# Gated linear-attention layer with feed-forward branch over sixteen sequences

A Trainium2 kernel in raw Bass, and a series of changes to it. Each change is traced through the code, then its result is given.

The kernel runs five engine programs, SP, GpSimd, PE, ACT and DVE, that are ordered only by semaphores. In the preparation SP loads 27 weight chunks through eight staging slots, ACT copies all but `comb` into the F32R tensors `whi` and `wwhole`, and DVE writes the low parts or tests whether the F32R copy is exact. The test's flag chooses between resident weights and weights streamed again by SP in every half. Sixteen sequences then pass in two halves of 256 tokens each: PE accumulates in the PSUM banks `fb[0..3]` and `ab[0..3]`, and ACT and DVE take the results out into SBUF. Each `Signal` counts a fixed number of increments per half, so a wait names the half and the step within it.

## The inputs

The reference program's inputs, by name, type and shape:

~~~text
L0_attn_hidden_states: float32 [16, 512, 256]
L0_attn_up_w: float32 [512, 256]
L0_attn_gate_w: float32 [512, 256]
L0_attn_conv_w: float32 [512, 4]
L0_attn_conv_b: float32 [512]
L0_attn_q_w: float32 [64, 512]
L0_attn_k_w: float32 [64, 512]
L0_attn_g_w: float32 [64, 512]
L0_attn_g_b: float32 [64]
L0_attn_tau_w: float32 [64, 512]
L0_attn_tau_b: float32 [64]
L0_attn_ig_w1: float32 [16, 512]
L0_attn_ig_w2: float32 [512, 16]
L0_attn_ig_b2: float32 [512]
L0_attn_residual_weight: float32 [512]
L0_attn_norm_weight: float32 [512]
L0_attn_down_w: float32 [256, 512]
L0_ffn_w1_w: float32 [1024, 256]
L0_ffn_w1_s: float32 [1024]
L0_ffn_w2_w: float32 [1024, 256]
L0_ffn_w2_s: float32 [1024]
L0_ffn_h1_w: float32 [1024, 1024]
L0_ffn_h1_s: float32 [1024]
L0_ffn_h2_w: float32 [1024, 1024]
L0_ffn_h2_s: float32 [1024]
L0_ffn_w3_w: float32 [256, 1024]
L0_ffn_w3_s: float32 [256]
~~~

## The kernel

This version passes the check below. Parts that the changes do not touch are left out, as marked.

~~~python
from contextlib import ExitStack
import concourse.bass as bass
import numpy as np
from concourse import mybir
F32 = mybir.dt.float32
F32R = mybir.dt.float32r
ALU = mybir.AluOpType
ACT = mybir.ActivationFunctionType
P = 128
B, T, H = 16, 512, 256
DI, K, R, W = 512, 64, 16, 4
F = 1024
CH = 128
NC = 2
N = CH * NC
HALVES = T // N
HB, DB, FB = H // P, DI // P, F // P
LEVELS = 7
UP = CH // 2
MOVING = 3 * CH // 2
STEP = (32, 8, 2)
EPS = 1e-5
KEPS2 = 1e-24
STAGE = 1024
SLOTS = 8
LOG_DEG = 10
CHUNKS = (["up"] + [f"w1{k}" for k in range(2)] + [f"w2{k}" for k in range(2)] + ["gate", "proj"]
          + [f"h1{k}" for k in range(5)] + ["comb"] + [f"h1{k}" for k in range(5, 8)] + ["down"]
          + [f"h2{k}" for k in range(8)] + ["w30", "w31"])
Z = 2 * R
ZB = 3 * Z
ZK = ZB + 2
COMB = CHUNKS.index("comb")
SPLIT = {"up": 0, "gate": 1, "proj": 2, "down": 3}
LOADS = [(n, m) for n in ("w1", "h1", "h2") for m in range(FB)] + [("w3", 0), ("w3", 1)]
WHOLE = {n: i for i, n in enumerate(c for c in CHUNKS if c not in SPLIT and c != "comb")}
def log1p_ratio():
    e = (np.cos(np.pi * (np.arange(400) + 0.5) / 400) + 1) / 2
    c = np.polynomial.Chebyshev.fit(e, np.log1p(e) / e, LOG_DEG, domain=[0, 1])
    return [float(x) for x in c.convert(kind=np.polynomial.Polynomial).coef]
class Signal:
    def __init__(self, sem, per_half, primed=0):
        self.sem, self.n, self.primed = sem, per_half, primed
    def at(self, half, k=None):
        seq, place = half
        k = self.n if k is None else k
        return seq * (HALVES * self.n) + (place * self.n + k + self.primed)
class SeqSignal:
    def __init__(self, sem, per_seq):
        self.sem, self.n = sem, per_seq
    def at(self, seq, k=None):
        return seq * self.n + (self.n if k is None else k)
def layer_program(nc, x, stage_w, ig1t, ig2t, convw, convb, projb, resw, normw, s1, s2, sh1, sh2, s3, ident,
                  masks, out):
    ctx = ExitStack()
    with ctx:
        def sb(name, shape, dt=F32):
            return ctx.enter_context(nc.sbuf_tensor(name, shape, dt))
        def sig(name, per_half, primed=0):
            return Signal(ctx.enter_context(nc.semaphore(name)), per_half, primed)
        def seq_sig(name, per_seq):
            return SeqSignal(ctx.enter_context(nc.semaphore(name)), per_seq)
        def sem(name):
            return ctx.enter_context(nc.semaphore(name))
        def at_same_place(name, shape, dt, place):
            return nc.alloc_sbuf_tensor_at(name, shape, dt, offset=place)
        def next_place():
            return -(-nc.sbuf_base // 32) * 32
        def lie_off(blocks):
            gap = (wwhole_place + 64 * blocks - next_place()) % 512
            if gap:
                sb(f"gap{next_place()}", [P, gap // 4])
# ... lines 73 to 86 left out
        sh1_s, sh2_s = sb("sh1_s", [P, FB]), sb("sh2_s", [P, FB])
        s3_s = sb("s3_s", [P, H])
        ident_s = sb("ident_s", [P, P])
        pair_mask = sb("pair_mask", [P, UP])
        in_block = [sb(f"in_block{m}", [P, CH // m]) for m in (2, 8, 32)]
        sub_block = [sb(f"sub_block{m}", [P, 4]) for m in (2, 8)]
        ones = sb("ones", [P, CH])
        minus_half = sb("minus_half", [P, NC])
        stream = at_same_place("stream", [P, 2, STAGE], F32, wwhole_place)
        inexact = sb("inexact", [P, len(WHOLE)])
        inexact_sum = sb("inexact_sum", [P, 1])
        general = sb("general", [1, 1], mybir.dt.int32)
        xin = sb("xin", [P, HALVES, NC, H])
        lie_off(7)
        xnth, xntl = sb("xnth", [P, HB, N], F32R), sb("xntl", [P, HB, N], F32R)
        hid0h, hid0l = sb("hid0h", [P, FB, N], F32R), sb("hid0l", [P, FB, N], F32R)
        hid1_place = next_place()
        hid1h, hid1l = sb("hid1h", [P, FB, N], F32R), sb("hid1l", [P, FB, N], F32R)
        stage_more = at_same_place("stage_more", [P, 2, STAGE], F32, hid1_place)
# ... lines 106 to 142 left out
        fb = [ctx.enter_context(nc.psum_tensor(f"fb{i}", [P, 512], F32)) for i in range(4)]
        abx = ctx.enter_context(nc.psum_tensor("ab", [P, 4, 512], F32))
# ... lines 145 to 187 left out
        G_ABS = 2 * NC + 1
        G_POLY = G_ABS + LOG_DEG + 2
# ... lines 190 to 194 left out
        CONSTS = [(ig1w, ig1t), (ig2raw[ZB:ZB + 1, :], ig2t[R:R + 1, :]), (ig2raw[ZB + 1:ZK, :], ig2t[R:R + 1, :]), (convw_s, convw), (convb_s, convb), (projb_s, projb), (resw_s, resw),
                  (normw_s, normw), (s1_s, s1), (s2_s, s2), (sh1_s, sh1), (sh2_s, sh2), (s3_s, s3), (ident_s, ident),
                  (pair_mask, masks[:, LEVELS - 1, :])] + [(ig2raw[i * R:(i + 1) * R, :], ig2t[0:R, :]) for i in range(6)]
        def stage_slot(n):
            return (sgate[:].rearrange("p d t -> p (d t)"), shift[:].rearrange("p d t -> p (d t)"),
                    v[:].rearrange("p c d -> p (c d)"), raw[:].rearrange("p a b t -> p (a b t)"), stage_more[:, 0, :], stage_more[:, 1, :],
                    mixed[:], small[:, 0:STAGE])[n % SLOTS]
        def rows(c):
            return slice(c * K, (c + 1) * K)
        kx, qs = t3[rows(1), :], small[rows(0), UP + 4 * CH:UP + 6 * CH].rearrange("p (c t) -> p c t", c=NC)
        def later(ap, m, r):
            return ap.rearrange("p (s t) -> p s t", t=4 * m)[:, :, (r + 1) * m:]
        def streamed(ap, m, r):
            first, n = (0, 3, 5)[r] * CH // 4, (3 - r) * CH // 4
            return ap[..., first:first + n].rearrange("p (s t) -> p s t" if len(ap.shape) == 2 else "p c (s t) -> p c s t", t=(3 - r) * m)
        def rounds(engine):
            return nc.Fori(0, B - 1, engines=[engine.engine], hint_back_edge=True)
        block = ctx.enter_context(nc.Block())
        @block.sync
        def _(sp):
            sp.sem_inc(x_out[1], 16)
            loaded = 0
            for n in range(len(CHUNKS)):
                if n >= SLOTS:
                    sp.wait_ge(prep_act, n - SLOTS + 1)
                    sp.wait_ge(prep_dve, n - SLOTS + 1)
                sp.dma_start(stage_slot(n), stage_w[n]).then_inc(stage_in[n % SLOTS], 16)
                if n == 0:
                    sp.dma_start(xin[:, 0, :, :], x[0]).then_inc(x_in[0], 16)
                for dst, src in CONSTS[loaded:loaded + (1 if n < 4 else 2)] if n else []:
                    sp.dma_start(dst[:], src).then_inc(const_in, 16)
                    loaded += 1
            assert loaded == len(CONSTS)
            def load_weights(me, i):
                seq, p = me
                name, m = LOADS[i]
                if i < 2:
                    sp.wait_ge(w3_mm.sem, w3_mm.at((seq, p - 1)))
                else:
                    used, m_used = LOADS[i - 2]
                    mm = {"w1": l1_mm, "h1": h1_mm, "h2": h2_mm}[used]
                    sp.wait_ge(mm.sem, mm.at(me, m_used + 1))
                if name == "w3":
                    src, dst = stage_w[CHUNKS.index(f"w3{m}")], stream[:, i % 2, :]
                else:
                    first, n = CHUNKS.index(name + "0"), 4 if name == "w1" else FB
                    src = stage_w[first:first + n, :, m * P:(m + 1) * P].rearrange("k p o -> p k o")
                    dst = stream[:, i % 2, 0:n * P].rearrange("p (k o) -> p k o", k=n)
                sp.dma_start(dst, src).then_inc(stream_in[i % 2], 16)
            def half(seq, p, last, exact):
                me = (seq, p)
                if not (last and p == HALVES - 1):
                    if p == 0:
                        sp.wait_ge(x_out[1], seq * 16 + 16)
                        sp.dma_start(xin[:, 1, :, :], x[seq * HALVES + 1]).then_inc(x_in[1], 16)
                    else:
                        sp.wait_ge(x_out[0], seq * 16 + 16)
                        sp.dma_start(xin[:, 0, :, :], x[seq * HALVES + HALVES]).then_inc(x_in[0], 16)
                if not exact:
                    for i in range(len(LOADS)):
                        load_weights(me, i)
                sp.wait_ge(fin_d.sem, fin_d.at(me))
                sp.dma_start(out[seq * HALVES + p], xin[:, p, :, :]).then_inc(x_out[p], 16)
            def sequences(exact):
                with rounds(sp) as seq:
                    for p in range(HALVES):
                        half(seq, p, False, exact)
                for p in range(HALVES):
                    half(B - 1, p, True, exact)
            sp.wait_ge(flag_dve, 2)
            inexact_weights = sp.value_load(general[0:1, 0:1])
            with sp.If(inexact_weights == 0):
                sequences(True)
            with sp.Else():
                sequences(False)
            sp.wait_ge(x_out[0], B * 16)
            sp.wait_ge(x_out[1], B * 16 + 16)
        @block.gpsimd
        def _(pool):
            pool.memset(minus_half[:], -0.5).then_inc(prep_pool, 1)
            pool.memset(ones[:], 1.0).then_inc(prep_pool, 1)
            pool.memset(xbuf[:], 0.0).then_inc(prep_pool, 1)
            pool.memset(later_k[:], 1.0).then_inc(prep_pool, 1)
            pool.wait_ge(prep_pool, 1)
            def normalise(me):
                pool.wait_ge(var_d.sem, var_d.at(me))
                pool.tensor_tensor(rstd[:], varp[:], minus_half[:], ALU.pow).then_inc(rstd_d.sem, 1)
            def half(seq, p, last):
                me = (seq, p)
                pool.wait_ge(qk_ev.sem, qk_ev.at(me, 2 * NC))
                pool.tensor_tensor(k_sq[:], k_s, k_s, ALU.mult).then_inc(ksq_d.sem, 1)
                pool.wait_ge(ss_d.sem, ss_d.at(me))
                pool.tensor_tensor(rkn[:], ssk[:], minus_half[:], ALU.pow).then_inc(rkn_d.sem, 1)
                if not (last and p == HALVES - 1):
                    normalise(me)
                pool.wait_ge(msq_d.sem, msq_d.at(me))
                pool.tensor_tensor(rms[:], msq[:], minus_half[:], ALU.pow).then_inc(rms_d.sem, 1)
            normalise((0, -1))
            with rounds(pool) as seq:
                for p in range(HALVES):
                    half(seq, p, False)
            for p in range(HALVES):
                half(B - 1, p, True)
        @block.tensor
        def _(pe):
            def wide(o, pairs, start=True, stop=True):
                for i, (a, b) in enumerate(pairs):
                    mm = pe.matmul(o, a, b, start=start and i == 0, stop=stop and i == len(pairs) - 1)
                return mm
            def three(whi_b, wlo_b, ah, al):
                return [(whi_b, ah), (whi_b, al), (wlo_b, ah)]
            def split_w(name, k, lo, hi, width):
                i = SPLIT[name]
                return whi[:, i, k * width + lo:k * width + hi], wlo[:, i, k * width + lo:k * width + hi]
            def ffn_weight(exact, name, k, m):
                if exact:
                    return (wwhole[:, WHOLE[f"w3{k // 4}"], (k % 4) * H:(k % 4 + 1) * H] if name == "w3" else
                            wwhole[:, WHOLE[f"{name}{k}"], m * P:(m + 1) * P])
                if name == "w3":
                    return stream[:, LOADS.index((name, k // 4)) % 2, (k % 4) * H:(k % 4 + 1) * H]
                if name == "w2":
                    name, k = "w1", HB + k
                return stream[:, LOADS.index((name, m)) % 2, k * P:(k + 1) * P]
            def loaded(exact, me, name, m):
                if not exact:
                    seq, p = me
                    i = LOADS.index((name, m))
                    per_half = len(LOADS) // 2
                    pe.wait_ge(stream_in[i % 2], seq * (16 * HALVES * per_half) + 16 * (p * per_half + i // 2 + 1))
            def parts(exact, *aps):
                return aps if exact else tuple(a.bitcast(F32) for a in aps)
            up, w10 = whi[:, SPLIT["up"], :], wwhole[:, WHOLE["w10"], :]
            def plain(bank, count):
                for i in range(count):
                    w, t = i // 2 % 6 * P, i % 2 * N
                    pe.matmul(fb[bank][:, 0:N], up[:, w:w + P], w10[:, t:t + N], start=(i == 0), stop=(i == count - 1))
            pe.wait_ge(prep_act, CHUNKS.index("w10") + 1)
            plain(3, 34)
            pe.wait_ge(const_in, 16 * len(CONSTS))
            pe.wait_ge(stage_in[COMB % SLOTS], 16 * (COMB // SLOTS + 1))
            for h in range(HB):
                for d in range(DB):
                    mm = pe.matmul(ab[0][:, h * R:(h + 1) * R], stage_slot(COMB)[:, d * H + h * P:d * H + (h + 1) * P],
                                   ig1w[:, d, :], start=(d == 0), stop=(d == DB - 1))
            mm.then_inc(prep_pe, 1)
            def ln_transpose(me, first=False):
                pe.wait_ge(xn_d.sem, xn_d.at(me))
                if not first and me[1] == 0:
                    pe.wait_ge(kd_lo.sem, kd_lo.at(me[0]))
                for h in range(HB):
                    for c in range(NC):
                        mm = pe.transpose(ab[2][:, h * N + c * CH:h * N + (c + 1) * CH], xn[:, c, h * P:(h + 1) * P], ident_s[:])
                mm.then_inc(ln_mm.sem, 1)
            ln_transpose((0, -1), True)
            plain(2, 96)
            def half(seq, p, last, exact):
                me, prev = (seq, p), (seq, p - 1)
                xh, xl = xnth, xntl
                pe.wait_ge(ln_hi.sem, ln_hi.at(prev))
                pe.wait_ge(ln_lo.sem, ln_lo.at(prev))
                both = [combs[:, k, :, :].rearrange("p a r -> p (a r)") for k in range(HB)]
                pe.matmul(ab[2][0:Z, 0:N], both[0], xh[:, 0, :], start=True, stop=False)
                for k in range(HB):
                    pe.matmul(ab[2][0:R, 0:N], combs[:, k, 0, :], xl[:, k, :], start=False, stop=False)
                pe.matmul(ab[2][0:Z, 0:N], both[1], xh[:, 1, :], start=False, stop=True).then_inc(z_mm.sem, 1)
                for b in range(2):
                    pe.wait_ge(o_d.sem, o_d.at(prev, b + 1))
# ... lines 362 to 367 left out
                def layer1(m):
                    if m in (0, 2):
                        pe.wait_ge(fin_d.sem, fin_d.at(prev, m // 2 + 1))
                    elif m == 1:
                        pe.wait_ge(msq_d.sem, msq_d.at(prev))
                    elif m >= 4:
                        pe.wait_ge(l1_d.sem, l1_d.at(me, m - 3))
                    loaded(exact, me, "w1", m)
                    for j, w in enumerate(("w1", "w2")):
                        pairs = []
                        for k in range(HB):
                            wb = ffn_weight(exact, w, k, m)
                            pairs += [(wb, a) for a in parts(exact, xh[:, k, :], xl[:, k, :])]
                        mm = wide(fb[m % 4][:, j * N:(j + 1) * N], pairs)
                    mm.then_inc(l1_mm.sem, 1)
                def gate(b):
                    if b == 0:
                        pe.wait_ge(z_lo.sem, z_lo.at(me))
                    else:
                        pe.wait_ge(fin_d.sem, fin_d.at(prev))
# ... lines 388 to 397 left out
                def input_gate(c):
                    if c == 1:
                        pe.wait_ge(gate_ev.sem, gate_ev.at(me))
                    pe.wait_ge(z_lo.sem, z_lo.at(me))
                    pe.matmul(ab[2 + c][:], zs[:, c * CH:(c + 1) * CH], ig2s[:], start=True, stop=True).then_inc(ig_mm.sem, 1)
                for m in range(4, FB):
                    if m == FB - 2:
# ... lines 405 to 422 left out
                mm.then_inc(pr_mm.sem, 1)
                def hidden_first(name, ih, il, done, in_hi, in_lo, outs=2):
                    for m in range(outs):
                        loaded(exact, me, name, m)
                    for k in range(FB):
                        if k % 2 == 0:
                            pe.wait_ge(in_hi.sem, in_hi.at(me, k // 2 + 1))
                            pe.wait_ge(in_lo.sem, in_lo.at(me, k // 2 + 1))
                        for m in range(outs):
                            wb = ffn_weight(exact, name, k, m)
                            mm = wide(fb[m // 2][:, (m % 2) * N:(m % 2 + 1) * N], [(wb, a) for a in parts(exact, ih[:, k, :], il[:, k, :])],
                                      start=(k == 0 and m % 2 == 0), stop=(k == FB - 1 and m % 2 == 1))
                            if k == FB - 1:
                                mm.then_inc(done.sem, 1)
                def hidden(name, b, ih, il, done):
                    for m in (2 * b, 2 * b + 1):
                        loaded(exact, me, name, m)
                        for k in range(FB):
                            wb = ffn_weight(exact, name, k, m)
                            mm = wide(fb[b][:, (m % 2) * N:(m % 2 + 1) * N],
                                      [(wb, a) for a in parts(exact, ih[:, k, :], il[:, k, :])], start=(k == 0), stop=(k == FB - 1))
                        mm.then_inc(done.sem, 1)
# ... lines 445 to 458 left out
                pe.wait_ge(qd_d.sem, qd_d.at(me))
                pe.matmul(ab[3][:, 0:CH], kx, t1[rows(1), :], start=True, stop=True).then_inc(dg_mm.sem, 1)
                pe.wait_ge(v_d.sem, v_d.at(me))
                pe.wait_ge(levq_d.sem, levq_d.at(me))
# ... lines 463 to 470 left out
                def state_update():
                    pe.wait_ge(kd_hi.sem, kd_hi.at(seq))
                    pe.wait_ge(kd_lo.sem, kd_lo.at(seq))
                    pe.wait_ge(vhi_d.sem, vhi_d.at(me))
                    pe.wait_ge(vlo_d.sem, vlo_d.at(me))
                    pe.wait_ge(cross_lo.sem, cross_lo.at(me))
                    pe.wait_ge(att_d.sem, att_d.at(me, 9))
                    hi_lo = [kd[:, c, :, :].rearrange("p a k -> p (a k)") for c in range(NC)]
                    pe.matmul(ab[3][:], hi_lo[0], vh[:, 0, :], start=True, stop=False)
                    for c in range(NC):
                        pe.matmul(ab[3][rows(0), :], kd[:, c, 0, :], vl[:, c, :], start=False, stop=False)
                    pe.matmul(ab[3][:], hi_lo[1], vh[:, 1, :], start=False, stop=True).then_inc(su_mm.sem, 1)
                def outputs():
                    pe.wait_ge(vhi_d.sem, vhi_d.at(me))
                    pe.wait_ge(vlo_d.sem, vlo_d.at(me))
                    pe.wait_ge(mask_d.sem, mask_d.at(me))
                    pe.wait_ge(cross_lo.sem, cross_lo.at(me))
                    pe.wait_ge(att_d.sem, att_d.at(me))
                    pe.wait_ge(att_sc.sem, att_sc.at(me))
                    pe.wait_ge(att_hi.sem, att_hi.at(me))
                    pe.wait_ge(att_lo.sem, att_lo.at(me))
                    if p == 1:
                        pe.wait_ge(st_lo.sem, st_lo.at(seq))
                        pe.wait_ge(q_lo.sem, q_lo.at(seq))
                    out_block = [(ab[d // 2][:, (d % 2) * N:(d % 2 + 1) * N], slice(d * P, (d + 1) * P)) for d in range(DB)]
                    for d, (o, cols) in enumerate(out_block):
                        first = [(vh[:, 0, cols], atth[:]), (vh[:, 0, cols], attl[:]), (vl[:, 0, cols], atth[:])]
                        if p == 1:
                            first += [(stateh[:, cols], qhl), (statel[:, cols], qhl)]
                        wide(o, first, start=(d % 2 == 0), stop=False)
                    for d, (o, cols) in enumerate(out_block):
                        mm = pe.matmul(o[:, CH:N], v[:, 1, cols], att[:, 1, :], start=False, stop=(d % 2 == 1))
                        if d % 2 == 1:
                            mm.then_inc(ot_mm.sem, 1)
                for b in range(4):
                    pe.wait_ge(gelu1_d.sem, gelu1_d.at(me, 2 * b + 2))
                    if b == 0 and exact:
                        pe.wait_ge(gelu1_d.sem, gelu1_d.at(me, 4))
                        hidden_first("h2", hid1h, hid1l, h2_mm, hid1_hi, hid1_lo, 4)
                    elif b == 0:
                        hidden_first("h2", hid1h, hid1l, h2_mm, hid1_hi, hid1_lo)
                    elif b > 1 or not exact:
                        hidden("h2", b, hid1h, hid1l, h2_mm)
                    if b == 2:
                        if p == 0:
                            state_update()
                        outputs()
                        if not (last and p == HALVES - 1):
                            ln_transpose(me)
                for k in range(FB):
                    if k % 2 == 0:
                        pe.wait_ge(hid2_hi.sem, hid2_hi.at(me, k // 2 + 1))
                        pe.wait_ge(hid2_lo.sem, hid2_lo.at(me, k // 2 + 1))
                    if k == 0:
                        pe.wait_ge(gelu2_d.sem, gelu2_d.at(me, 6))
                    if k % 4 == 0:
                        loaded(exact, me, "w3", k // 4)
                    wb = ffn_weight(exact, "w3", k, None)
# ... lines 529 to 549 left out
                mm.then_inc(rs_mm.sem, 1)
            def sequences(exact):
                with rounds(pe) as seq:
                    for p in range(HALVES):
                        half(seq, p, False, exact)
                for p in range(HALVES):
                    half(B - 1, p, True, exact)
            pe.wait_ge(prep_pool, 4)
            pe.wait_ge(flag_dve, 1)
            pe.matmul(fb[0][0:1, 0:1], inexact_sum[:], ones[:, 0:1], start=True, stop=True).then_inc(flag_pe, 1)
            pe.wait_ge(flag_dve, 2)
            inexact_weights = pe.value_load(general[0:1, 0:1])
# ... lines 562 to 566 left out
        def _(act):
            def ln_high(me):
                act.wait_ge(ln_mm.sem, ln_mm.at(me))
                if me[1] >= 0:
                    act.wait_ge(l1_mm.sem, l1_mm.at(me))
                act.activation(xnth[:], ab[2][:].rearrange("p (h t) -> p h t", h=HB), ACT.Copy).then_inc(ln_hi.sem, 1)
            for n, name in enumerate(CHUNKS):
                if name == "comb":
                    act.wait_ge(const_in, 16 * len(CONSTS))
                    act.wait_ge(prep_pe, 1)
                    act.activation(combs[:, :, 0, :], ab[0][:, 0:HB * R].rearrange("p (h r) -> p h r", h=HB), ACT.Copy).then_inc(prep_act, 1)
                    continue
                if n == COMB + 6:
                    ln_high((0, -1))
                act.wait_ge(stage_in[n % SLOTS], 16 * (n // SLOTS + 1))
                if name == "down":
                    for d in range(DB):
                        mul = act.activation(whi[:, SPLIT[name], d * H:(d + 1) * H], stage_slot(n)[:, d * H:(d + 1) * H], ACT.Copy,
                                             scale=normw_s[:, d:d + 1])
                    mul.then_inc(prep_act, 1)
                elif name in SPLIT:
                    act.activation(whi[:, SPLIT[name], :], stage_slot(n), ACT.Copy).then_inc(prep_act, 1)
                else:
                    act.activation(wwhole[:, WHOLE[name], :], stage_slot(n), ACT.Copy).then_inc(prep_act, 1)
            def half(seq, p, last):
                me, prev = (seq, p), (seq, p - 1)
                act.preload_act_table_set("silu_and_others")
                for b in range(2):
                    act.wait_ge(up_mm.sem, up_mm.at(me, b + 1))
                    if b == 0:
                        act.wait_ge(halo_d.sem, halo_d.at(prev))
                    act.activation(xbuf[:, 2 * b:2 * b + 2, W - 1:], ab[b][:].rearrange("p (d t) -> p d t", d=2), ACT.Copy).then_inc(x_ev.sem, 1)
# ... lines 599 to 603 left out
                for part in (0, 2):
                    act.activation(zs[Z * part:Z * (part + 1), :], ab[2][0:Z, 0:N], ACT.Copy).then_inc(z_ev.sem, 1)
                def high(src, dst, b, done):
                    act.activation(dst[:, 2 * b:2 * b + 2, :], src, ACT.Copy).then_inc(done.sem, 1)
                def silu(m):
                    if m == 0:
# ... lines 610 to 613 left out
                    if m >= 4:
                        act.wait_ge(l1_d.sem, l1_d.at(me, m - 3))
                    act.activation(silu1[:, m % 4, :], fb[m % 4][:, 0:N], ACT.Silu, scale=s1_s[:, m:m + 1]).then_inc(silu_d.sem, 1)
                def hid0(b):
                    act.wait_ge(l1_d.sem, l1_d.at(me, 2 * b + 2))
                    high(raw[:, b % 2, :, :], hid0h, b, hid0_hi)
                def gate(b):
                    act.wait_ge(gate_mm.sem, gate_mm.at(me, b + 1))
                    act.activation(sgate[:, 2 * b:2 * b + 2, :], ab[2 + b][:].rearrange("p (d t) -> p d t", d=2), ACT.Silu).then_inc(gate_ev.sem, 1)
                def input_gate(c):
                    act.wait_ge(ig_mm.sem, ig_mm.at(me, c + 1))
                    act.activation(tanhv[:, c, :], ab[2 + c][:], ACT.Tanh, scale=0.5).then_inc(tanh_d.sem, 1)
# ... lines 626 to 677 left out
                act.preload_act_table_set("gelu_and_others")
                def gelu(mm, scales, dst, b, done, done_hi, free):
                    act.wait_ge(mm.sem, mm.at(me, 2 * b + 2))
                    if free is not None:
# ... lines 682 to 714 left out
                if p == 0:
                    act.wait_ge(st_sum.sem, st_sum.at(seq))
                    act.activation(stateh[rows(0), :], state, ACT.Copy)
                    act.activation(stateh[rows(1), :], state, ACT.Copy).then_inc(st_hi.sem, 1)
            act.wait_ge(prep_dve, len(CHUNKS))
            with rounds(act) as seq:
                for p in range(HALVES):
# ... lines 722 to 725 left out
        def _(dve):
            poly = log1p_ratio()
            for s in (o_d, fin_d, msq_d, halo_d, w3_mm):
                dve.sem_inc(s.sem, s.primed)
            def low(dst, src, hi):
                return dve.tensor_tensor(dst, src, hi.bitcast(F32), ALU.subtract)
            def statistics(me):
                seq, p = me
                if p == -1:
                    nxt = 0
                    dve.wait_ge(x_in[0], 16)
                else:
                    nxt = 1 - p
                    dve.wait_ge(x_in[nxt], seq * 16 + (16 if p == 0 else 32))
                for c in range(NC):
                    dve.bn_stats(stats[:, c, :], xin[:, nxt, c, :]).then_inc(stat_d.sem, 1)
            def variances(me):
                for c in range(NC):
                    ag = dve.bn_aggr(mv[:, c, :], stats[:, c, :])
                ag.then_inc(stat_d.sem, 1)
                dve.wait_ge(stat_d.sem, stat_d.at(me, 3))
                dve.tensor_scalar(varp[:], mv[:, :, 1], EPS, None, ALU.add).then_inc(var_d.sem, 1)
# ... lines 748 to 754 left out
            def ln_low(me):
                dve.wait_ge(ln_hi.sem, ln_hi.at(me))
                low(xntl[:], ab[2][:].rearrange("p (h t) -> p h t", h=HB), xnth[:]).then_inc(ln_lo.sem, 1)
            flags = hid0l[:].rearrange("p (a f) t -> p a (f t)", a=2)
            for n, name in enumerate(CHUNKS):
                if name == "comb":
                    dve.wait_ge(const_in, 16 * len(CONSTS))
                    dve.wait_ge(prep_pe, 1)
                    dve.wait_ge(prep_act, n + 1)
                    for blocks, m in zip(in_block, (2, 8, 32)):
                        red = dve.tensor_reduce(blocks[:], ident_s[:].rearrange("p (g r) -> p g r", r=m), mybir.AxisListType.X, ALU.add)
# ... lines 766 to 776 left out
                    dve.tensor_scalar(projb_half[:], projb_s[:], 0.5, None, ALU.mult)
                    low(combs[:, :, 1, :], ab[0][:, 0:HB * R].rearrange("p (h r) -> p h r", h=HB), combs[:, :, 0, :]).then_inc(prep_dve, 1)
                    statistics((0, -1))
                    continue
# ... lines 781 to 785 left out
                elif n == COMB + 8:
                    ln_low((0, -1))
                dve.wait_ge(stage_in[n % SLOTS], 16 * (n // SLOTS + 1))
                dve.wait_ge(prep_act, n + 1)
                if name in SPLIT:
                    if name == "down":
                        for d in range(DB):
                            t = slice(d * H, (d + 1) * H)
                            st = dve.scalar_tensor_tensor(wlo[:, SPLIT[name], t], stage_slot(n)[:, t], normw_s[:, d:d + 1],
                                                          whi[:, SPLIT[name], t].bitcast(F32), ALU.mult, ALU.subtract)
                        st.then_inc(prep_dve, 1)
                    else:
                        low(wlo[:, SPLIT[name], :], stage_slot(n), whi[:, SPLIT[name], :]).then_inc(prep_dve, 1)
                else:
                    if n > 1:
                        dve.wait_ge(prep_dve, n - 1)
                    dve.scalar_tensor_tensor(flags[:, n % 2, :], stage_slot(n), 1.0, wwhole[:, WHOLE[name], :].bitcast(F32), ALU.mult,
                                             ALU.not_equal, accum_out=inexact[:, WHOLE[name]:WHOLE[name] + 1]).then_inc(prep_dve, 1)
            dve.wait_ge(prep_dve, len(CHUNKS))
            dve.tensor_reduce(inexact_sum[:], inexact[:], mybir.AxisListType.X, ALU.add).then_inc(flag_dve, 1)
            dve.wait_ge(flag_pe, 1)
            dve.tensor_copy(general[:], fb[0][0:1, 0:1]).then_inc(flag_dve, 1)
            def half(seq, p, last):
                me, prev = (seq, p), (seq, p - 1)
                def layer1(m):
                    if m >= 4:
                        dve.wait_ge(hid0_lo.sem, hid0_lo.at(me, m // 2 - 1))
                    dve.wait_ge(silu_d.sem, silu_d.at(me, m + 1))
                    dve.scalar_tensor_tensor(raw[:, (m // 2) % 2, m % 2, :], fb[m % 4][:, N:2 * N], s2_s[:, m:m + 1],
                                             silu1[:, m % 4, :], ALU.mult, ALU.mult).then_inc(l1_d.sem, 1)
                def hid0(b):
                    dve.wait_ge(hid0_hi.sem, hid0_hi.at(me, b + 1))
                    low(hid0l[:, 2 * b:2 * b + 2, :], raw[:, b % 2, :, :], hid0h[:, 2 * b:2 * b + 2, :]).then_inc(hid0_lo.sem, 1)
                def conv(j):
                    for d in range(DB):
                        if j == 1:
                            dve.wait_ge(tap0.sem, tap0.at(me, d + 1))
                        else:
                            dve.wait_ge(conv_d.sem, conv_d.at(me, (j - 2) * DB + d + 1))
                        dve.scalar_tensor_tensor(shift[:, d, :], xbuf[:, d, j:j + N], convw_s[:, d, j:j + 1], shift[:, d, :],
                                                 ALU.mult, ALU.add).then_inc(conv_d.sem, 1)
                conv(1)
                dve.wait_ge(z_ev.sem, z_ev.at(me))
                low(zs[Z:2 * Z, :], ab[2][0:Z, 0:N], zs[0:Z, :]).then_inc(z_lo.sem, 1)
                conv(2)
                layer1(0)
                layer1(1)
                conv(3)
                layer1(2)
                layer1(3)
                hid0(0)
                layer1(4)
                dve.wait_ge(shift_hi.sem, shift_hi.at(me))
                low(partl[:], shift[:], parth[:]).then_inc(shift_lo.sem, 1)
                layer1(5)
                hid0(1)
# ... lines 842 to 846 left out
                def done(ins):
                    step[0] += 1
                    ins.then_inc(gs.sem, 1)
                def need(k):
                    dve.wait_ge(gs.sem, gs.at(me, k))
# ... lines 852 to 907 left out
                two = bsum.rearrange("p (u two) -> p u two", two=2)
                dve.tensor_tensor(lev_1, two[:, :, 1], two[:, :, 0], ALU.subtract).then_inc(levarg_d.sem, 1)
                dve.wait_ge(it_d.sem, it_d.at(me))
                dve.wait_ge(qk_ev.sem, qk_ev.at(me))
# ... lines 912 to 926 left out
                for i in (1, 2):
                    for r in range(3):
                        dve.tensor_tensor(streamed(lev_q[i], STEP[i], r), streamed(lev_q[i], STEP[i], r), later(q_s, STEP[i], r), ALU.mult)
                dve.tensor_tensor(pair_q[:, 0:UP], lev_1, q_s.rearrange("p (u two) -> p u two", two=2)[:, :, 1], ALU.mult).then_inc(levq_d.sem, 1)
                both = work[:, CH:3 * CH].rearrange("p (l t) -> p l t", l=2)
                dve.tensor_tensor(both, both, kg.unsqueeze(1).to_broadcast([P, 2, CH]), ALU.mult).then_inc(levk_d.sem, 1)
                def hidden_low(dst, hi, b, done_hi, done_lo):
                    dve.wait_ge(done_hi.sem, done_hi.at(me, b + 1))
                    low(dst[:, 2 * b:2 * b + 2, :], raw[:, b % 2, :, :], hi[:, 2 * b:2 * b + 2, :]).then_inc(done_lo.sem, 1)
                merged = [0]
                def merge(ins):
                    merged[0] += 1
                    ins.then_inc(att_d.sem, 1)
                def merge_before():
                    dve.wait_ge(att_d.sem, att_d.at(me, merged[0]))
                def pairs():
                    dve.wait_ge(lv_mm.sem, lv_mm.at(me))
                    dve.tensor_tensor(mprod, pair_out[:, :, 0:UP], pair_mask[:].unsqueeze(1).to_broadcast([P, NC, UP]),
                                      ALU.mult).then_inc(mask_d.sem, 1)
                    merge(dve.tensor_tensor(att[:], pair_out[:, :, UP:], ident_s[:].unsqueeze(1).to_broadcast([P, NC, CH]), ALU.mult))
                    dve.wait_ge(mask_d.sem, mask_d.at(me))
                    merge_before()
                    odd_t = att[:].rearrange("p c (u two) -> p c u two", two=2)[:, :, :, 1]
                    merge(dve.tensor_tensor(odd_t, odd_t, mprod, ALU.add))
                def fours(i, r):
                    m = STEP[i]
                    merge_before()
                    upper = att[:].rearrange("p c (s t) -> p c s t", t=4 * m)[:, :, :, (r + 1) * m:]
                    merge(dve.scalar_tensor_tensor(upper, streamed(lev_out[i], m, r), sub_block[2 - i][:, r:r + 1],
                                                   upper, ALU.mult, ALU.add))
# ... lines 957 to 962 left out
                def thirty_twos():
                    merge_before()
                    dve.tensor_copy(att[0:32, :, 32:64], lev_out[0][96:128, :, 0:32])
                    dve.tensor_copy(att[0:64, :, 64:128], lev_out[0][0:64, :, 32:96])
                    merge(dve.tensor_copy(att[64:96, :, 96:128], lev_out[0][64:96, :, 96:128]))
# ... lines 968 to 970 left out
                    dve.tensor_scalar(qs[:, 0, :], t1[rows(0), :], 1.0, None, ALU.mult)
                    dve.tensor_scalar(qs[:, 1, :], t1[rows(1), :], earlier_q[rows(1), :], None, ALU.mult).then_inc(qs_d.sem, 1)
                hidden_low(hid1l, hid1h, 1, hid1_hi, hid1_lo)
                dve.wait_ge(sq_mm.sem, sq_mm.at(me))
                dve.wait_ge(lv_mm.sem, lv_mm.at(me))
                dve.tensor_reduce(ssk[:], ab[2][:, CH + MOVING:2 * CH + MOVING].rearrange("p (c k) -> p c k", c=NC), mybir.AxisListType.X,
                                  ALU.add).then_inc(sq_k.sem, 1)
                dve.wait_ge(sq_k.sem, sq_k.at(me))
                dve.tensor_scalar(ssk[:], ssk[:], KEPS2, None, ALU.max).then_inc(ss_d.sem, 1)
                pairs()
                hidden_low(hid1l, hid1h, 2, hid1_hi, hid1_lo)
                for r in range(3):
                    fours(2, r)
                hidden_low(hid1l, hid1h, 3, hid1_hi, hid1_lo)
                dve.wait_ge(rkn_d.sem, rkn_d.at(me))
                dve.wait_ge(vhi_d.sem, vhi_d.at(me))
                used = NC if p == 0 else 1
                low(vl[:, 0:used, :], v[:, 0:used, :], vh[:, 0:used, :]).then_inc(vlo_d.sem, 1)
                if p == 1:
                    dve.wait_ge(q_hi.sem, q_hi.at(seq))
                    low(qhl[rows(1), :].rearrange("p (c t) -> p c t", c=NC), qs,
                        qhl[rows(0), :].rearrange("p (c t) -> p c t", c=NC)).then_inc(q_lo.sem, 1)
                dve.wait_ge(cross_hi.sem, cross_hi.at(me))
# ... lines 994 to 1012 left out
                def outputs(b):
                    dve.wait_ge(ot_mm.sem, ot_mm.at(me, b + 1))
                    for d in (2 * b, 2 * b + 1):
                        o = dve.scalar_tensor_tensor(shift[:, d, :], shift[:, d, :], resw_s[:, d:d + 1], ab[b][:, (d % 2) * N:(d % 2 + 1) * N],
                                                     ALU.mult, ALU.add)
                    o.then_inc(o_d.sem, 1)
# ... lines 1019 to 1031 left out
                dve.wait_ge(xg_hi.sem, xg_hi.at(me))
                low(partl[:], sgate[:], parth[:]).then_inc(xg_lo.sem, 1)
                hidden_low(hid0l, hid0h, 3, hid2_hi, hid2_lo)
                if not (last and p == HALVES - 1):
                    ln_low(me)
                dve.wait_ge(sq_d.sem, sq_d.at(me))
                dve.tensor_reduce(sqsum, sq.rearrange("p d t -> p t d"), mybir.AxisListType.X, ALU.add).then_inc(sqsum_d.sem, 1)
                dve.wait_ge(w3_mm.sem, w3_mm.at(me))
                for c in range(NC):
                    dve.tensor_tensor(ffn[:, c, :], fb[2 * c][:, 0:H], s3_s[:], ALU.mult).then_inc(fin_d.sem, 1)
                dve.wait_ge(fin_d.sem, fin_d.at(me, 2))
                dve.tensor_tensor(xin[:, p, :, :], xin[:, p, :, :], ffn[:], ALU.add).then_inc(fin_d.sem, 1)
                if p == 0:
                    dve.wait_ge(st_hi.sem, st_hi.at(seq))
                    low(statel[rows(0), :], state, stateh[rows(0), :])
                    low(statel[rows(1), :], state, stateh[rows(0), :]).then_inc(st_lo.sem, 1)
                dve.wait_ge(rs_mm.sem, rs_mm.at(me))
                dve.tensor_scalar(msq[:], fb[1][:, 0:NC], 1.0 / DI, EPS, ALU.mult, ALU.add).then_inc(msq_d.sem, 1)
                dve.wait_ge(fin_d.sem, fin_d.at(me, 3))
                dve.wait_ge(rms_d.sem, rms_d.at(me))
# ... lines 1052 to 1059 left out
def kernel(**inputs):
# ... lines 1061 to 1065 left out
    def blocks(w):
        t = w.T.reshape(-1, P, w.shape[0])
        return t.transpose(1, 0, 2).reshape(P, -1)
    def columns(s):
        return s.reshape(-1, P).T
# ... lines 1071 to 1103 left out
    for name, v in arrays.items():
        arrays[name] = v = _np.ascontiguousarray(v)
        args.append(nc.dram_tensor(name, v.shape, _mybir.dt.from_np(v.dtype), kind="ExternalInput").ap())
    args[0] = args[0].rearrange("b h c p d -> (b h) p c d")
    out = nc.dram_tensor("out", (B, HALVES, NC, P, H), F32, kind="ExternalOutput").ap()
# ... lines 1109 to 1112 left out
~~~

## The check

Each version is built for the chip and then run in the instruction-level simulator with its race detector on. The run must end, and the outputs must be finite and agree with the reference within bounds. A version can fail by a data race (a PSUM bank conflict among them), a semaphore race, a deadlock, NaN or inf, wrong values, a read of memory that it has not written, or a refusal by the build. The simulator fills memory that was never written with NaN and refuses most reads of bytes that still belong to an earlier tile.

## Change 1, to the kernel above

~~~diff
--- before.py
+++ after.py
@@ -213,18 +213,15 @@
         @block.sync
         def _(sp):
             sp.sem_inc(x_out[1], 16)
-            loaded = 0
             for n in range(len(CHUNKS)):
+                if n == SLOTS - 1:
+                    sp.dma_start(xin[:, 0, :, :], x[0]).then_inc(x_in[0], 16)
+                    for dst, src in CONSTS:
+                        sp.dma_start(dst[:], src).then_inc(const_in, 16)
                 if n >= SLOTS:
                     sp.wait_ge(prep_act, n - SLOTS + 1)
                     sp.wait_ge(prep_dve, n - SLOTS + 1)
                 sp.dma_start(stage_slot(n), stage_w[n]).then_inc(stage_in[n % SLOTS], 16)
-                if n == 0:
-                    sp.dma_start(xin[:, 0, :, :], x[0]).then_inc(x_in[0], 16)
-                for dst, src in CONSTS[loaded:loaded + (1 if n < 4 else 2)] if n else []:
-                    sp.dma_start(dst[:], src).then_inc(const_in, 16)
-                    loaded += 1
-            assert loaded == len(CONSTS)
             def load_weights(me, i):
                 seq, p = me
                 name, m = LOADS[i]
~~~

SP now issues the load of `xin[:, 0, :, :]` and all of `CONSTS` together just before chunk `SLOTS - 1`, instead of spread over the chunks. Two things are to be checked: whether every engine that reads `xin` or a constant waits for the full `x_in[0]` or `const_in` count, and whether SP reaches these loads, and every later chunk, without waiting on work that needs them.

`statistics((0, -1))` on DVE reads `xin[:, 0]` only after `dve.wait_ge(x_in[0], 16)`, the full count of that one load. `CONSTS` has 15 entries plus six more `ig2raw` rows, 21 in all, so `16 * len(CONSTS)` is 336. PE waits for 336 before the `comb` matmuls, and ACT and DVE each wait for it in their `comb` branch, n = 12. The first printed use of a constant in the chunk loops outside that branch is `normw_s` for `down`, n = 16, behind the same wait in each program. No printed wait uses a partial count, so the order in which the 21 loads land does not matter.

`SLOTS - 1` is 7, and SP's first wait in the loop stands at n = 8. SP therefore issues chunks 0 to 6, then `xin` and the constants, then chunk 7, with nothing to wait for. The wait at n = 8 asks for `prep_act` 1 and `prep_dve` 1, which chunk 0 gives from `stage_in[0]` alone. The first wait that needs the `comb` step is `prep_act` 13 at n = 20, long after the constants were issued.

Verdict: it passes the check.

Result: the version passed the check.

## Change 2, on top of change 1

~~~diff
--- before.py
+++ after.py
@@ -24,9 +24,8 @@
 STAGE = 1024
 SLOTS = 8
 LOG_DEG = 10
-CHUNKS = (["up"] + [f"w1{k}" for k in range(2)] + [f"w2{k}" for k in range(2)] + ["gate", "proj"]
-          + [f"h1{k}" for k in range(5)] + ["comb"] + [f"h1{k}" for k in range(5, 8)] + ["down"]
-          + [f"h2{k}" for k in range(8)] + ["w30", "w31"])
+CHUNKS = (["up"] + [f"w1{k}" for k in range(2)] + [f"w2{k}" for k in range(2)] + ["gate", "proj", "comb"]
+          + [f"h1{k}" for k in range(8)] + ["down"] + [f"h2{k}" for k in range(8)] + ["w30", "w31"])
 Z = 2 * R
 ZB = 3 * Z
 ZK = ZB + 2
@@ -93,6 +92,7 @@
         ones = sb("ones", [P, CH])
         minus_half = sb("minus_half", [P, NC])
         stream = at_same_place("stream", [P, 2, STAGE], F32, wwhole_place)
+        wplain = at_same_place("wplain", [P, len(WHOLE), STAGE], F32, wwhole_place)
         inexact = sb("inexact", [P, len(WHOLE)])
         inexact_sum = sb("inexact_sum", [P, 1])
         general = sb("general", [1, 1], mybir.dt.int32)
@@ -221,7 +221,10 @@
                 if n >= SLOTS:
                     sp.wait_ge(prep_act, n - SLOTS + 1)
                     sp.wait_ge(prep_dve, n - SLOTS + 1)
-                sp.dma_start(stage_slot(n), stage_w[n]).then_inc(stage_in[n % SLOTS], 16)
+                if CHUNKS[n] == "w31":
+                    sp.dma_start(wplain[:, WHOLE[CHUNKS[n]], :], stage_w[n]).then_inc(stage_in[n % SLOTS], 16)
+                else:
+                    sp.dma_start(stage_slot(n), stage_w[n]).then_inc(stage_in[n % SLOTS], 16)
             def load_weights(me, i):
                 seq, p = me
                 name, m = LOADS[i]
@@ -321,12 +324,20 @@
             def parts(exact, *aps):
                 return aps if exact else tuple(a.bitcast(F32) for a in aps)
             up, w10 = whi[:, SPLIT["up"], :], wwhole[:, WHOLE["w10"], :]
-            def plain(bank, count):
+            def plain(bank, count, weights_at=0, moving_at=0):
                 for i in range(count):
-                    w, t = i // 2 % 6 * P, i % 2 * N
+                    w, t = weights_at + (i // 2 % 6) * P, moving_at + (i % 2) * N
                     pe.matmul(fb[bank][:, 0:N], up[:, w:w + P], w10[:, t:t + N], start=(i == 0), stop=(i == count - 1))
+            def narrow(bank, count):
+                for i in range(count):
+                    pe.matmul(fb[bank][0:R, 0:N], up[:, 0:R], w10[:, 0:N], start=True, stop=True)
+            def shifted(bank, places):
+                for i, (weights_at, moving_at) in enumerate(places):
+                    narrow((bank + i) % 4, 2)
+                    plain((bank + i) % 4, 14, weights_at, moving_at)
             pe.wait_ge(prep_act, CHUNKS.index("w10") + 1)
             plain(3, 34)
+            shifted(0, [(0, 16), (0, 32)])
             pe.wait_ge(const_in, 16 * len(CONSTS))
             pe.wait_ge(stage_in[COMB % SLOTS], 16 * (COMB // SLOTS + 1))
             for h in range(HB):
@@ -342,8 +353,9 @@
                     for c in range(NC):
                         mm = pe.transpose(ab[2][:, h * N + c * CH:h * N + (c + 1) * CH], xn[:, c, h * P:(h + 1) * P], ident_s[:])
                 mm.then_inc(ln_mm.sem, 1)
+            shifted(2, [(0, 48), (0, 64), (0, 80), (0, 96)])
             ln_transpose((0, -1), True)
-            plain(2, 96)
+            shifted(2, [(0, 112), (0, 128), (0, 8), (8, 8), (16, 0), (32, 0), (64, 0), (80, 160), (24, 104), (16, 96)])
             def half(seq, p, last, exact):
                 me, prev = (seq, p), (seq, p - 1)
                 xh, xl = xnth, xntl
@@ -583,6 +595,8 @@
                     mul.then_inc(prep_act, 1)
                 elif name in SPLIT:
                     act.activation(whi[:, SPLIT[name], :], stage_slot(n), ACT.Copy).then_inc(prep_act, 1)
+                elif name == "w31":
+                    act.sem_inc(prep_act, 1)
                 else:
                     act.activation(wwhole[:, WHOLE[name], :], stage_slot(n), ACT.Copy).then_inc(prep_act, 1)
             def half(seq, p, last):
@@ -796,8 +810,7 @@
                 else:
                     if n > 1:
                         dve.wait_ge(prep_dve, n - 1)
-                    dve.scalar_tensor_tensor(flags[:, n % 2, :], stage_slot(n), 1.0, wwhole[:, WHOLE[name], :].bitcast(F32), ALU.mult,
-                                             ALU.not_equal, accum_out=inexact[:, WHOLE[name]:WHOLE[name] + 1]).then_inc(prep_dve, 1)
+                    dve.tensor_reduce(inexact[:, WHOLE[name]:WHOLE[name] + 1], (stage_slot(n) if name != "w31" else wplain[:, WHOLE[name], :]).bitcast(mybir.dt.uint16).rearrange("p (o two) -> p o two", two=2)[:, :, 0], mybir.AxisListType.X, ALU.max).then_inc(prep_dve, 1)
             dve.wait_ge(prep_dve, len(CHUNKS))
             dve.tensor_reduce(inexact_sum[:], inexact[:], mybir.AxisListType.X, ALU.add).then_inc(flag_dve, 1)
             dve.wait_ge(flag_pe, 1)
~~~

`comb` moves to chunk seven, `w31` is loaded straight into `wplain`, the exactness test reads low `uint16` halves, and warm-up matmuls change. Two things are to be checked: whether ACT's `sem_inc` on `prep_act` for `w31` leaves every wait on that semaphore ordered after the copies it covers, and whether `inexact` is zero only for weights that `wwhole` holds exactly as F32R operands.

`CHUNKS` has 27 names and `w31` is n = 26. Every other increment of `prep_act` rides on an `act.activation` and marks that copy's completion. For `w31` ACT only waits for `stage_in[2]` at 64 and runs `act.sem_inc(prep_act, 1)`. The Trainium skill's PSUM page says that such a sequencer increment waits for earlier instructions to be dispatched, not finished.

SP loads `w31` after `prep_act` 19 and `prep_dve` 19, so the copies n = 19 to 25, seven of them, can still be queued on ACT when the `sem_inc` fires. `prep_act` then reads 20 while `h22`, n = 19, is not copied. DVE's `dve.wait_ge(prep_act, n + 1)` at n = 19 asks for 20, and either update can meet it; nothing orders the `sem_inc` behind that wait. A chip's data would survive, since DVE then reads only loaded bytes and its last wait, 27, needs every increment; the semaphore rule is what breaks.

The other place holds: `inexact` is zero only where all low halves are zero, which leaves at most eight significant bits per weight.

Verdict: it fails with a semaphore race.

Result: the version failed with a semaphore race.

~~~text
SemaphoreRace: Activation (I-5963) increments semaphore 109:prep_act from 26 to 27 and is not ordered after DVE (I-6787)'s wait for it >= 20, which can be met by Activation (I-5949) (incremented it to 20) and also by this update: on hardware the wait may pass after either.
~~~

## Change 3, to the kernel above

This one passes the check and is taken as given; a later change starts from it.

~~~diff
--- before.py
+++ after.py
@@ -324,12 +324,20 @@
             def parts(exact, *aps):
                 return aps if exact else tuple(a.bitcast(F32) for a in aps)
             up, w10 = whi[:, SPLIT["up"], :], wwhole[:, WHOLE["w10"], :]
-            def plain(bank, count):
+            def plain(bank, count, weights_at=0, moving_at=0):
                 for i in range(count):
-                    w, t = i // 2 % 6 * P, i % 2 * N
+                    w, t = weights_at + (i // 2 % 6) * P, moving_at + (i % 2) * N
                     pe.matmul(fb[bank][:, 0:N], up[:, w:w + P], w10[:, t:t + N], start=(i == 0), stop=(i == count - 1))
+            def narrow(bank, count):
+                for i in range(count):
+                    pe.matmul(fb[bank][0:R, 0:N], up[:, 0:R], w10[:, 0:N], start=True, stop=True)
+            def shifted(bank, places):
+                for i, (weights_at, moving_at) in enumerate(places):
+                    narrow((bank + i) % 4, 2)
+                    plain((bank + i) % 4, 14, weights_at, moving_at)
             pe.wait_ge(prep_act, CHUNKS.index("w10") + 1)
             plain(3, 34)
+            shifted(0, [(0, 16), (0, 32)])
             pe.wait_ge(const_in, 16 * len(CONSTS))
             pe.wait_ge(stage_in[COMB % SLOTS], 16 * (COMB // SLOTS + 1))
             for h in range(HB):
@@ -345,8 +353,9 @@
                     for c in range(NC):
                         mm = pe.transpose(ab[2][:, h * N + c * CH:h * N + (c + 1) * CH], xn[:, c, h * P:(h + 1) * P], ident_s[:])
                 mm.then_inc(ln_mm.sem, 1)
+            shifted(2, [(0, 48), (0, 64), (0, 80), (0, 96)])
             ln_transpose((0, -1), True)
-            plain(2, 96)
+            shifted(2, [(0, 112), (0, 128), (0, 8), (8, 8), (16, 0), (32, 0), (64, 0), (80, 160), (24, 104), (16, 96)])
             def half(seq, p, last, exact):
                 me, prev = (seq, p), (seq, p - 1)
                 xh, xl = xnth, xntl
~~~

## Change 4, on top of change 3

~~~diff
--- before.py
+++ after.py
@@ -24,9 +24,8 @@
 STAGE = 1024
 SLOTS = 8
 LOG_DEG = 10
-CHUNKS = (["up"] + [f"w1{k}" for k in range(2)] + [f"w2{k}" for k in range(2)] + ["gate", "proj"]
-          + [f"h1{k}" for k in range(5)] + ["comb"] + [f"h1{k}" for k in range(5, 8)] + ["down"]
-          + [f"h2{k}" for k in range(8)] + ["w30", "w31"])
+CHUNKS = (["up"] + [f"w1{k}" for k in range(2)] + [f"w2{k}" for k in range(2)] + ["gate", "proj", "comb"]
+          + [f"h1{k}" for k in range(8)] + ["down"] + [f"h2{k}" for k in range(8)] + ["w30", "w31"])
 Z = 2 * R
 ZB = 3 * Z
 ZK = ZB + 2
@@ -213,18 +212,15 @@
         @block.sync
         def _(sp):
             sp.sem_inc(x_out[1], 16)
-            loaded = 0
             for n in range(len(CHUNKS)):
+                if n == SLOTS - 1:
+                    sp.dma_start(xin[:, 0, :, :], x[0]).then_inc(x_in[0], 16)
+                    for dst, src in CONSTS:
+                        sp.dma_start(dst[:], src).then_inc(const_in, 16)
                 if n >= SLOTS:
                     sp.wait_ge(prep_act, n - SLOTS + 1)
                     sp.wait_ge(prep_dve, n - SLOTS + 1)
                 sp.dma_start(stage_slot(n), stage_w[n]).then_inc(stage_in[n % SLOTS], 16)
-                if n == 0:
-                    sp.dma_start(xin[:, 0, :, :], x[0]).then_inc(x_in[0], 16)
-                for dst, src in CONSTS[loaded:loaded + (1 if n < 4 else 2)] if n else []:
-                    sp.dma_start(dst[:], src).then_inc(const_in, 16)
-                    loaded += 1
-            assert loaded == len(CONSTS)
             def load_weights(me, i):
                 seq, p = me
                 name, m = LOADS[i]
@@ -513,19 +509,16 @@
                             mm.then_inc(ot_mm.sem, 1)
                 for b in range(4):
                     pe.wait_ge(gelu1_d.sem, gelu1_d.at(me, 2 * b + 2))
-                    if b == 0 and exact:
-                        pe.wait_ge(gelu1_d.sem, gelu1_d.at(me, 4))
-                        hidden_first("h2", hid1h, hid1l, h2_mm, hid1_hi, hid1_lo, 4)
-                    elif b == 0:
+                    if b == 0:
                         hidden_first("h2", hid1h, hid1l, h2_mm, hid1_hi, hid1_lo)
-                    elif b > 1 or not exact:
+                    else:
                         hidden("h2", b, hid1h, hid1l, h2_mm)
                     if b == 2:
                         if p == 0:
                             state_update()
                         outputs()
-                        if not (last and p == HALVES - 1):
-                            ln_transpose(me)
+                if not (last and p == HALVES - 1):
+                    ln_transpose(me)
                 for k in range(FB):
                     if k % 2 == 0:
                         pe.wait_ge(hid2_hi.sem, hid2_hi.at(me, k // 2 + 1))
@@ -808,8 +801,7 @@
                 else:
                     if n > 1:
                         dve.wait_ge(prep_dve, n - 1)
-                    dve.scalar_tensor_tensor(flags[:, n % 2, :], stage_slot(n), 1.0, wwhole[:, WHOLE[name], :].bitcast(F32), ALU.mult,
-                                             ALU.not_equal, accum_out=inexact[:, WHOLE[name]:WHOLE[name] + 1]).then_inc(prep_dve, 1)
+                    dve.tensor_reduce(inexact[:, WHOLE[name]:WHOLE[name] + 1], stage_slot(n).bitcast(mybir.dt.uint16).rearrange("p (o two) -> p o two", two=2)[:, :, 0], mybir.AxisListType.X, ALU.max).then_inc(prep_dve, 1)
             dve.wait_ge(prep_dve, len(CHUNKS))
             dve.tensor_reduce(inexact_sum[:], inexact[:], mybir.AxisListType.X, ALU.add).then_inc(flag_dve, 1)
             dve.wait_ge(flag_pe, 1)
~~~

`comb` and the constant loads are reordered, the `h2` block takes two outputs at a time with `ln_transpose` after it, and the exactness test reduces low `uint16` halves. Two things are to be checked: whether `stage_slot(COMB)` and the steps keyed to `COMB` keep their ordering at the new index, and whether `inexact` stays zero only for weights whose F32R copy in `wwhole` is exact.

`COMB` is 7, so `comb` lands in `small[:, 0:STAGE]` and PE waits for `stage_in[7]` at 16. SP issues `xin` and the 21 constants just before this load and has no wait before n = 8, so `const_in` reaches 336. `prep_pe` rides on the last `comb` matmul, and the eighth `prep_act` and `prep_dve` counts come behind it. Slot 7 is reloaded at n = 15, after both reach 8. `ln_high` stands at n = 13 and `ln_low` at n = 15. Offsets count from `COMB`, so ACT releases the six chunks 7 to 12 before it waits for `ln_mm`.

DVE reduces the low `uint16` of each word of `stage_slot(n)` by maximum; SP refills the slot only after that `prep_dve` increment. A zero maximum leaves every weight at most eight significant bits. The split in `low` rests on two F32R parts carrying fp32's 24 bits, so eight fit in one. The maxima are never negative, so a nonzero one survives the sums into `general`, which then selects the streamed path.

Verdict: it passes the check.

Result: the version passed the check.

## Change 5, to the kernel above

~~~diff
--- before.py
+++ after.py
@@ -492,14 +492,14 @@
                     if p == 1:
                         pe.wait_ge(st_lo.sem, st_lo.at(seq))
                         pe.wait_ge(q_lo.sem, q_lo.at(seq))
-                    out_block = [(ab[d // 2][:, (d % 2) * N:(d % 2 + 1) * N], slice(d * P, (d + 1) * P)) for d in range(DB)]
-                    for d, (o, cols) in enumerate(out_block):
+                    for d in range(DB):
+                        o = ab[d // 2][:, (d % 2) * N:(d % 2 + 1) * N]
+                        cols = slice(d * P, (d + 1) * P)
                         first = [(vh[:, 0, cols], atth[:]), (vh[:, 0, cols], attl[:]), (vl[:, 0, cols], atth[:])]
                         if p == 1:
                             first += [(stateh[:, cols], qhl), (statel[:, cols], qhl)]
-                        wide(o, first, start=(d % 2 == 0), stop=False)
-                    for d, (o, cols) in enumerate(out_block):
-                        mm = pe.matmul(o[:, CH:N], v[:, 1, cols], att[:, 1, :], start=False, stop=(d % 2 == 1))
+                        wide(o, first, stop=False)
+                        mm = pe.matmul(o[:, CH:N], v[:, 1, cols], att[:, 1, :], start=False, stop=True)
                         if d % 2 == 1:
                             mm.then_inc(ot_mm.sem, 1)
                 for b in range(4):
~~~

In `outputs()` each `d` now opens its own accumulation with `start=True` and finishes with its `att[:, 1, :]` matmul before the next `d` begins. Two things are to be checked: whether the even half of `ab[d // 2]` needs no further accumulation once the odd half's start clears the bank's written-bits, and whether each `ot_mm` increment follows every matmul into the bank it announces.

`o` is one 256-column half of a 512-column bank, and `wide(o, first, stop=False)` starts with `start=True`. Its first matmul writes all of `o`; the other two, or four when p is 1, add to it, and the `att[:, 1, :]` matmul adds to columns `CH:N`. For d = 0 and d = 2 that was the last matmul into the even half. The start of d = 1 or d = 3 then clears bits over the whole bank. The Trainium skill's PSUM page states that such a start clears bits and not data, so the finished even half keeps its sums, and no later matmul of `outputs()` adds there.

`mm.then_inc(ot_mm.sem, 1)` is attached at d = 1 and d = 3 to the last matmul into `ab[0]` and `ab[1]`. All other matmuls of `outputs()` into that bank come earlier in PE's program, and matmuls complete in program order. DVE's `outputs(b)` waits for `ot_mm` at b + 1 and in PSUM reads `ab[b]` only. When it reads `ab[0]`, PE goes on in `ab[1]`, another bank.

Verdict: it passes the check.

Result: the version passed the check.

## Change 6, on top of change 4

~~~diff
--- before.py
+++ after.py
@@ -509,16 +509,19 @@
                             mm.then_inc(ot_mm.sem, 1)
                 for b in range(4):
                     pe.wait_ge(gelu1_d.sem, gelu1_d.at(me, 2 * b + 2))
-                    if b == 0:
+                    if b == 0 and exact:
+                        pe.wait_ge(gelu1_d.sem, gelu1_d.at(me, 4))
+                        hidden_first("h2", hid1h, hid1l, h2_mm, hid1_hi, hid1_lo, 4)
+                    elif b == 0:
                         hidden_first("h2", hid1h, hid1l, h2_mm, hid1_hi, hid1_lo)
-                    else:
+                    elif b > 1 or not exact:
                         hidden("h2", b, hid1h, hid1l, h2_mm)
                     if b == 2:
                         if p == 0:
                             state_update()
                         outputs()
-                if not (last and p == HALVES - 1):
-                    ln_transpose(me)
+                        if not (last and p == HALVES - 1):
+                            ln_transpose(me)
                 for k in range(FB):
                     if k % 2 == 0:
                         pe.wait_ge(hid2_hi.sem, hid2_hi.at(me, k // 2 + 1))
~~~

The exact path again computes all four `h2` outputs for `b == 0` in one `hidden_first`, skips `b == 1`, and runs `ln_transpose(me)` straight after `outputs()`. Two things are to be checked: whether the wait for `gelu1_d.at(me, 4)` covers every read of `fb[0]` and `fb[1]` before they are overwritten, and whether all readers of `ab[2]` are finished when `ln_transpose` writes it.

`hidden_first` with `outs` 4 writes `fb[m // 2]`, that is `fb[0]` and `fb[1]`. ACT's `gelu` takes bank b at `h1` count 2b + 2, and PE's waits use `gelu1_d` 2b + 2 for the same bank, so 4 covers the reads of both banks. m = 0 and m = 2 carry `start` and clear their bank; m = 1 and m = 3 then overwrite their own half and add from there. `h2_mm` rises by four, b = 1 adds none, and b = 2 and 3 bring it to 8.

`ln_transpose` writes `ab[2]`. DVE's `ssk` reduction reads `ab[2]` and is closed by the `sq_k` wait before `pairs()`; the merges follow, and `outputs()` waits for `mask_d` and the full `att_d`. In p = 0 `ln_transpose` itself waits for `kd_lo`. Against the version it starts from, PE passes over only the wait for `gelu1_d` 8, the matmuls into `fb[3]` and, when streaming, their `stream_in` waits, which guard `stream` alone. `hidden_first` already held `hid1_hi` and `hid1_lo` at 4, which stand behind the bank-3 `gelu`, so no ordering is lost.

Verdict: it passes the check.

Result: the version passed the check.

## Change 7, on top of change 4

~~~diff
--- before.py
+++ after.py
@@ -509,16 +509,19 @@
                             mm.then_inc(ot_mm.sem, 1)
                 for b in range(4):
                     pe.wait_ge(gelu1_d.sem, gelu1_d.at(me, 2 * b + 2))
-                    if b == 0:
+                    if b == 0 and exact:
+                        pe.wait_ge(gelu1_d.sem, gelu1_d.at(me, 4))
+                        hidden_first("h2", hid1h, hid1l, h2_mm, hid1_hi, hid1_lo, 4)
+                    elif b == 0:
                         hidden_first("h2", hid1h, hid1l, h2_mm, hid1_hi, hid1_lo)
-                    else:
+                    elif b > 1 or not exact:
                         hidden("h2", b, hid1h, hid1l, h2_mm)
                     if b == 2:
                         if p == 0:
                             state_update()
                         outputs()
-                if not (last and p == HALVES - 1):
-                    ln_transpose(me)
+                        if not (last and p == HALVES - 1):
+                            ln_transpose(me)
                 for k in range(FB):
                     if k % 2 == 0:
                         pe.wait_ge(hid2_hi.sem, hid2_hi.at(me, k // 2 + 1))
@@ -827,7 +830,7 @@
                                                  ALU.mult, ALU.add).then_inc(conv_d.sem, 1)
                 conv(1)
                 dve.wait_ge(z_ev.sem, z_ev.at(me))
-                low(zs[Z:2 * Z, :], ab[2][0:Z, 0:N], zs[0:Z, :]).then_inc(z_lo.sem, 1)
+                low(zs[Z:Z + R, :], ab[2][0:R, 0:N], zs[0:R, :]).then_inc(z_lo.sem, 1)
                 conv(2)
                 layer1(0)
                 layer1(1)
@@ -978,11 +981,11 @@
                                   ALU.add).then_inc(sq_k.sem, 1)
                 dve.wait_ge(sq_k.sem, sq_k.at(me))
                 dve.tensor_scalar(ssk[:], ssk[:], KEPS2, None, ALU.max).then_inc(ss_d.sem, 1)
+                hidden_low(hid1l, hid1h, 2, hid1_hi, hid1_lo)
+                hidden_low(hid1l, hid1h, 3, hid1_hi, hid1_lo)
                 pairs()
-                hidden_low(hid1l, hid1h, 2, hid1_hi, hid1_lo)
                 for r in range(3):
                     fours(2, r)
-                hidden_low(hid1l, hid1h, 3, hid1_hi, hid1_lo)
                 dve.wait_ge(rkn_d.sem, rkn_d.at(me))
                 dve.wait_ge(vhi_d.sem, vhi_d.at(me))
                 used = NC if p == 0 else 1
~~~

The four-output `h2` order returns, the low part of `zs` is written for `R` rows instead of `Z`, and two `hidden_low` calls move before `pairs()`. Two things are to be checked: whether every `zs` row that `input_gate` contracts is written with the value `ig2s` expects, and whether ACT and PE can deliver `hid1_hi` for both calls without waiting on `pairs()`.

R is 16 and Z is 32. ACT's loop `for part in (0, 2)` writes `zs` rows 0 to 31 and 64 to 95. DVE's subtraction used to fill rows 32 to 63; `zs[Z:Z + R, :]` now fills rows 32 to 47. Rows 48 to 63 have no printed writer. They stand for the low parts of `ab[2]` rows 16 to 31, the products of the second half of `combs`.

In the first half PE's `input_gate(0)` waits for `z_lo`, which the shortened write still increments, and then takes `zs[:, c * CH:(c + 1) * CH]` as its stationary operand over all rows. It contracts sixteen rows that were never written. On a chip they would be stale bytes multiplied into the gate, so the fault is real there too.

The moved `hidden_low` calls wait for `hid1_hi` at 3 and 4. PE waits for `pairs()` in `state_update()`, through `att_d`, and in `outputs()`, both after `hidden_first("h2", ...)`. Those calls also stand behind `sq_mm` and `lv_mm`, whose section follows the input gate, so the read of `zs` is met first.

Verdict: it reads memory that it has not written, or goes out of bounds.

Result: the version read memory that it had not written, or went out of bounds.

~~~text
RuntimeError: Attempt to read data for sbuf tensor zs (id: 54) accessed memory that's partially uninitialized
~~~
